# A change to a kernel

A Trainium2 kernel in raw Bass. Each change is traced through the code before it is run; then its result is given, and at the end why.

## The inputs

From the reference program:

~~~python
kernel_name = 'mk_gnn_preln_d2_gnn_r8_c8ffa0'
~~~

The reference program's inputs, by name, type and shape:

~~~text
x: float32 [12500, 256]
src: int32 [200000]
dst: int32 [200000]
edge_attr_64: float32 [200000, 64]
L0_gnn_W1: float32 [256, 256]
L0_gnn_al1: float32 [4, 64]
L0_gnn_ar1: float32 [4, 64]
L0_gnn_W2: float32 [256, 256]
L0_gnn_al2: float32 [4, 64]
L0_gnn_ar2: float32 [4, 64]
L1_gnn_W1: float32 [64, 256]
L1_gnn_b1: float32 [256]
L1_gnn_W2: float32 [256, 256]
L1_gnn_b2: float32 [256]
L1_gnn_U1: float32 [512, 256]
L1_gnn_c1: float32 [256]
L1_gnn_U2: float32 [256, 256]
L1_gnn_c2: float32 [256]
~~~

## The kernel

This version passes the check below. Parts that the changes do not touch are left out, as marked.

~~~python
from contextlib import ExitStack
import concourse.bass as bass
from concourse import mybir
P = 128
F = 256
H = 4
D = F // H
HW = D + 1
ROW = H * HW
NR = 64
U = 16
R = H * U
G4 = 4
# ... lines 14 to 16 left out
BANKS = 4
# ... lines 18 to 26 left out
        self.eng, self.sem, self.n = eng, sem, 0
    def run(self, ins):
        self.n += 1
        ins.then_inc(self.sem, 1)
        self.eng.wait_ge(self.sem, self.n)
class LoopLinked:
    def __init__(self, eng, sem, turn, per):
        self.eng, self.sem, self.turn, self.per, self.n = eng, sem, turn, per, 0
    def run(self, ins):
        self.n += 1
        assert self.n <= self.per
        ins.then_inc(self.sem, 1)
        self.eng.wait_ge(self.sem, self.turn * self.per + self.n)
# ... lines 40 to 42 left out
        self.NT = -(-n // P)
        self.EB = -(-e // P)
        self.LAST = n - (self.NT - 1) * P
# ... lines 46 to 51 left out
def allocators(nc, ctx, phase):
# ... lines 53 to 59 left out
    def lasting(name):
        return outer[0].enter_context(nc.semaphore(f"{phase}_{name}"))
    made = []
    sem.made, sem.lasting = made, lasting
# ... lines 64 to 73 left out
def constants(nc, K):
    with ExitStack() as ctx:
        sb, ps, sem = allocators(nc, ctx, "constants")
        col_i, row_i, head_i, fill = (sb(n, s, I32) for n, s in
                                ((("col_i", [P, P])), ("row_i", [P, 1]), ("head_i", [H, R]), ("fill", [R, 2])))
        iotas, linked = sem("iotas"), sem("dve_linked")
# ... lines 80 to 106 left out
def pad_edges(nc, S, K, M, src, dst, attr):
    EB, E = S.EB, S.E
    tail = EB * P - E
    with ExitStack() as ctx:
        sb, ps, sem = allocators(nc, ctx, "pad")
        nodes = sb("nodes", [1, 2, P + 1], I32)
# ... lines 113 to 118 left out
        nodes_up, padded, loaded, falls_up, summed, linked = (sem(n) for n in (
# ... lines 120 to 140 left out
        def _(pool):
            pool.memset(nodes[:, 0, :], S.NT * P - 1).then_inc(nodes_up, 1)
            pool.memset(nodes[:, 1, :], 0).then_inc(nodes_up, 1)
# ... lines 144 to 148 left out
        def _(dve):
            link = Linked(dve, linked)
            dve.memset(zeros[:, :], 0.0).then_inc(zeros_up, 1)
            dve.wait_ge(loaded, 32)
# ... lines 153 to 156 left out
def sort_edges(nc, S, K, M, attr):
    EB, E = S.EB, S.E
    with ExitStack() as ctx:
        sb, ps, sem = allocators(nc, ctx, "sort")
# ... lines 161 to 176 left out
        before = sb("before", [P, P])
# ... lines 178 to 180 left out
        numbered, loaded, split, resorted, stored, which_free, which_up, moved_up, attr_stored, linked = (sem(n) for n in (
            "numbered", "loaded", "split", "resorted", "stored", "which_free", "which_up", "moved_up", "attr_stored", "dve_linked"))
        gathered = sem.lasting("gathered")
# ... lines 184 to 186 left out
        scattered = [sem.lasting(f"scattered{d}") for d in range(2)]
        passed = sem("passed")
        block = phase_block(nc, ctx, sem)
        def where_unsorted(eng, name, body):
# ... lines 191 to 194 left out
            eng.sem_inc(passed, 1)
        @block.sync
        def _(sp):
            def body():
                line = lambda t: t.rearrange("(p c) -> p c", p=P)
                sp.dma_start(dst_s[:, :], line(M.dst_e)).then_inc(loaded, 16)
                sp.dma_start(src_s[:, :], line(M.src_e)).then_inc(loaded, 16)
                sp.wait_ge(scattered[0], 16 * EB)
                sp.dma_start(record[:, :, :], M.record[0].rearrange("(c p) f -> p c f", p=P)).then_inc(loaded, 16)
                sp.wait_ge(scattered[1], 16 * EB)
                sp.dma_start(record[:, :, :], M.record[1].rearrange("(p c) f -> p c f", p=P)).then_inc(loaded, 16)
                sp.wait_ge(resorted, 1)
                sp.dma_start(line(M.dst_e), dst_s[:, :]).then_inc(stored, 16)
                sp.dma_start(line(M.src_e), src_s[:, :]).then_inc(stored, 16)
                sp.wait_ge(stored, 32)
                sp.wait_ge(M.attr_up, 32)
                rows = M.attr.rearrange("(p c) f -> p c f", p=P)
                with sp.Fori(0, EB) as c:
                    sp.wait_ge(moved_up, c + 1)
                    sp.dma_start(rows[:, bass.ds(c, 1), :], moved[:, :].unsqueeze(1)).then_inc(attr_stored, 16)
                    sp.wait_ge(attr_stored, c * 16 + 16)
                    sp.sem_inc(which_free, 1)
            where_unsorted(sp, "sp", body)
        @block.gpsimd
        def _(pool):
            def body():
                pool.iota(number[:, :], [[1, EB]], base=0, channel_multiplier=EB).then_inc(numbered, 1)
                for d in range(2):
                    with pool.Fori(0, EB) as c:
# ... lines 224 to 227 left out
                        pool.sem_inc(sent_free[d], 1)
                with pool.Fori(0, EB) as c:
                    hold(pool, which_up, c + 1, passed)
                    pool.indirect_dma_start(moved[:, :], None, attr, bass.IndirectOffsetOnAxis(which[:, :], 0)).then_inc(gathered, 16)
                    pool.wait_ge(gathered, c * 16 + 16)
                    pool.sem_inc(moved_up, 1)
# ... lines 234 to 246 left out
        def _(dve):
            def body():
                link = Linked(dve, linked)
                link.run(dve.tensor_scalar(before[:, :], K.col[:, :], K.row[:, 0:1], None, ALU.is_gt))
                dve.wait_ge(loaded, 32)
# ... lines 252 to 256 left out
                for d in range(2):
                    if d:
                        dve.wait_ge(loaded, 48)
# ... lines 260 to 264 left out
                    with dve.Fori(0, EB) as c:
                        each = LoopLinked(dve, count_linked[d], c, 1)
                        each.run(dve.scalar_tensor_tensor(counts[:, :], K.col[:, :], digit[:, bass.ds(c, 1)], counts[:, :],
                                                          ALU.is_equal, ALU.add))
                    dve.sem_inc(counts_up[d], 1)
# ... lines 270 to 273 left out
                    dve.sem_inc(sent_free[d], 1)
                    with dve.Fori(0, EB) as c:
                        each = LoopLinked(dve, rank_linked[d], c, 4)
                        dve.tensor_scalar(hot[:, :], K.col[:, :], digit[:, bass.ds(c, 1)], None, ALU.is_equal).then_inc(hot_up[d], 1)
                        dve.wait_ge(ranked[d], c + 1)
                        each.run(dve.tensor_tensor(place[:, :], before_p[:, :], base[:, :], ALU.add))
                        each.run(dve.tensor_tensor(own[:, :], place[:, :], hot[:, :], ALU.mult))
                        each.run(dve.tensor_reduce(place_f[:, :], own[:, :], AX.X, ALU.add))
                        each.run(dve.tensor_tensor(base[:, :], base[:, :], chunk_p[:, :], ALU.add))
                        dve.wait_ge(sent_free[d], c + 1)
                        dve.tensor_copy(sent[:, :].unsqueeze(1), record[:, bass.ds(c, 1), :])
                        dve.tensor_copy(place_i[:, :], place_f[:, :]).then_inc(sent_up[d], 1)
                dve.wait_ge(loaded, 64)
# ... lines 287 to 289 left out
                dve.sem_inc(which_free, 1)
                with dve.Fori(0, EB) as c:
                    dve.wait_ge(which_free, c + 1)
                    dve.tensor_copy(which[:, :], number[:, bass.ds(c, 1)]).then_inc(which_up, 1)
            where_unsorted(dve, "dve", body)
def visit_tables(nc, S, K, M):
    EB, V, NC, NT, E = S.EB, S.V, S.NC, S.NT, S.E
    W = EB + 1
    CH = 512
    with ExitStack() as ctx:
        sb, ps, sem = allocators(nc, ctx, "visits")
# ... lines 301 to 331 left out
        turned = ps("turned", [P, 2, 512])
        got = sem.lasting("rows_got")
        (numbered, loaded, linked, rows_up, broad, lists, local_up, turned_up, kept, prevs,
         stored, cols, edges_in) = (sem(n) for n in (
             "numbered", "ends_loaded", "dve_linked", "rows_up", "broad", "lists", "local_up",
             "turned_up", "turned_kept", "prevs", "stored", "tables_up", "broad_up"))
        chunks = [(a, min(CH, W - a)) for a in range(0, W, CH)]
        turns = [(which, c, min(4, NC - c)) for which in range(2) for c in range(0, NC, 4)]
        block = phase_block(nc, ctx, sem)
        @block.sync
        def _(sp):
            blocks = M.dst_e.rearrange("(o b e) -> o b e", e=P, o=1)
            sp.dma_start(ends[:, 0, :].unsqueeze(2), blocks[:, :, 0:1], allow_slow_non_contiguous=True).then_inc(loaded, 16)
            sp.dma_start(ends[:, 1, :].unsqueeze(2), blocks[:, :, P - 1:P], allow_slow_non_contiguous=True).then_inc(loaded, 16)
            sp.wait_ge(local_up, 1)
            sp.dma_start(M.dst_v[1:1 + V * P].rearrange("(c p e) -> p c e", p=P, e=P), dst_f[:, :, :]).then_inc(stored, 16)
            sp.wait_ge(lists, 1)
            sp.dma_start(M.dst_v[0:1].rearrange("(a b) -> a b", a=1), until[0:1, 0:1]).then_inc(stored, 16)
            sp.wait_ge(stored, 32)
# ... lines 351 to 353 left out
            sp.dma_start(by_visit(M.tile), tile_i[:, :].unsqueeze(2), allow_slow_non_contiguous=True).then_inc(stored, 16)
            sp.dma_start(by_visit(M.block), block_i[:, :].unsqueeze(2), allow_slow_non_contiguous=True).then_inc(stored, 16)
            sp.wait_ge(local_up, 3)
            sp.dma_start(M.local_row.rearrange("(c p e) -> p c e", p=P, e=P), local_h[:, :, :]).then_inc(stored, 16)
            sp.wait_ge(kept, len(turns))
            sp.dma_start(M.local_col, local_t[:, :]).then_inc(stored, 16)
            sp.dma_start(M.src_col, src_t[:, :]).then_inc(stored, 16)
            sp.wait_ge(cols, 1)
            sp.dma_start(M.apart.rearrange("(c p e) -> p c e", p=P, e=P), same[:, :, :]).then_inc(stored, 16)
            sp.dma_start(by_visit(M.alike), alike[:, :].unsqueeze(2), allow_slow_non_contiguous=True).then_inc(stored, 16)
            sp.dma_start(by_visit(M.whole), whole[:, :].unsqueeze(2), allow_slow_non_contiguous=True).then_inc(stored, 16)
            sp.dma_start(by_visit(M.goes_on), same0[:, :].unsqueeze(2), allow_slow_non_contiguous=True).then_inc(stored, 16)
            sp.wait_ge(stored, 32 + 9 * 16)
        @block.tensor
        def _(pe):
            pe.wait_ge(rows_up, 1)
            for n, (a, w) in enumerate(chunks * 2):
                row = until if n < len(chunks) else skip
                if n >= 2:
                    pe.wait_ge(broad, n - 1)
                pe.matmul(bcast[:, n % 2, 0:w], K.ones[0:1, :], row[0:1, a:a + w], start=True, stop=True).then_inc(edges_in, 1)
            pe.wait_ge(local_up, 3)
            for n, (which, c, w) in enumerate(turns):
                if n >= 2:
                    pe.wait_ge(kept, n - 1)
                for k in range(w):
                    mm = pe.transpose(turned[:, n % 2, k * P:k * P + P], (src_f if which else local)[:, c + k, :], K.ident[:, :])
                mm.then_inc(turned_up, 1)
        @block.gpsimd
        def _(pool):
            pool.iota(rows_d[:, 0, 0:NC], [[P, NC]], base=0, channel_multiplier=1).then_inc(numbered, 1)
            pool.wait_ge(lists, 3)
            for table, rows in ((M.dst_e, rows_d), (M.src_e, rows_s)):
                for c in range(NC):
                    pool.indirect_dma_start(rows[:, c, :], None, table.rearrange("(b e) -> b e", e=P),
                                            bass.IndirectOffsetOnAxis(block_i[:, c:c + 1], 0)).then_inc(got, 16)
        @block.scalar
        def _(act):
            for n, (which, c, w) in enumerate(turns):
                act.wait_ge(turned_up, n + 1)
                out = (src_t if which else local_t)[:, c * P:(c + w) * P]
                act.activation(out, turned[:, n % 2, 0:w * P], ACT.Copy).then_inc(kept, 1)
        @block.vector
        def _(dve):
            link = Linked(dve, linked)
# ... lines 399 to 402 left out
            dve.wait_ge(loaded, 32)
# ... lines 404 to 408 left out
            link.run(dve.tensor_tensor_scan(until[:, 1:W], one[:, 1:W], junk[0:1, 0:EB], 0.0, ALU.mult, ALU.add))
# ... lines 410 to 413 left out
            dve.sem_inc(rows_up, 1)
# ... lines 415 to 419 left out
            dve.sem_inc(lists, 1)
            for c in range(NC):
                link.run(dve.scalar_tensor_tensor(junk[:, :], until_b[:, :], number[:, c:c + 1], ones_b[:, :],
                                                  ALU.is_le, ALU.mult, accum_out=count[:, c:c + 1]))
                link.run(dve.scalar_tensor_tensor(junk[:, :], until_b[:, :], number[:, c:c + 1], skip_b[:, :],
                                                  ALU.is_le, ALU.mult, accum_out=tile_v[:, c:c + 1]))
# ... lines 426 to 428 left out
            link.run(dve.tensor_scalar(tile_c[:, :], tile_v[:, :], NT - 1.0, None, ALU.min))
            link.run(dve.tensor_scalar(tile_m[:, :], tile_v[:, :], -float(P), None, ALU.mult))
            dve.tensor_copy(tile_i[:, :], tile_c[:, :]).then_inc(lists, 1)
            dve.wait_ge(got, 2 * NC * 16)
            dve.tensor_copy(dst_f[:, :, :], rows_d[:, :, :]).then_inc(local_up, 1)
            link.run(dve.tensor_copy(src_f[:, :, :], rows_s[:, :, :]))
            dve.wait_ge(local_up, 1)
            link.run(dve.tensor_tensor(local[:, :, :], dst_f[:, :, :], tile_m[:, :].unsqueeze(2).broadcast_to([P, NC, P]), ALU.add))
            dve.tensor_copy(local_h[:, :, :], local[:, :, :]).then_inc(local_up, 2)
            dve.wait_ge(prevs, 16)
            link.run(dve.tensor_tensor(same[:, :, :], dst_f[:, :, :], prev_f[:, :, :], ALU.is_equal))
            link.run(dve.tensor_copy(same0[:, :], same[:, :, 0]))
            link.run(dve.tensor_scalar(same[:, :, :], same[:, :, :], -1.0, BIG, ALU.add, ALU.mult))
            dve.tensor_reduce(alike[:, :], same[:, :, 1:P], AX.X, ALU.min)
            dve.tensor_reduce(whole[:, :], same[:, :, :], AX.X, ALU.min).then_inc(cols, 1)
def attention_weights(nc, K, M, W_dram, al, ar, Waug, layer):
    with ExitStack() as ctx:
        sb, ps, sem = allocators(nc, ctx, f"weights{layer}")
        w = sb("w", [P, 2, F])
        a = sb("a", [P, 2, F])
        prod = sb("prod", [P, 2, 2, F])
        loaded, linked = sem("w_loaded"), sem("dve_linked")
        block = phase_block(nc, ctx, sem)
        @block.sync
        def _(sp):
            sp.dma_start(w[:, :, :], W_dram.rearrange("(k p) f -> p k f", p=P)).then_inc(loaded, 16)
            for n, v in enumerate((al, ar)):
                row = v.rearrange("(o h) d -> o (h d)", o=1)
                sp.dma_start(a[:, n, :], row.broadcast_to([P, F])).then_inc(loaded, 16)
        @block.vector
        def _(dve):
            link = Linked(dve, linked)
            dve.wait_ge(loaded, 48)
            for k in range(2):
                row = Waug[:, k, 0:ROW].rearrange("p (h d) -> p h d", d=HW)
                dve.tensor_copy(row[:, :, 0:D], w[:, k, :].rearrange("p (h d) -> p h d", d=D))
                for n in range(2):
                    link.run(dve.tensor_tensor(prod[:, k, n, :], w[:, k, :], a[:, n, :], ALU.mult))
                    out = row[:, :, D] if n == 0 else Waug[:, k, ROW:ROW + H]
                    link.run(dve.tensor_reduce(out, prod[:, k, n, :].rearrange("p (h d) -> p h d", d=D), AX.X, ALU.add))
# ... lines 469 to 479 stand in the diff
def half(g, p):
    return g // 2 if isinstance(g, int) else (g - p) // 2
def tiles_of(table, tile, n):
    return table[bass.ds(tile * P, n * P), :].rearrange("(k p) f -> p k f", p=P)
# ... lines 484 to 489 stand in the diff
    with ExitStack() as ctx:
        sb, ps, sem = allocators(nc, ctx, "project1" if first else "project2")
        xin = sb("xin", [P, 2, G4, F]) if first else None
        stats = sb("stats", [P, 2, G4, nc.vector.BN_STATS_DIM])
        mv = sb("mv", [P, 2, G4, 2])
        den = sb("den", [P, 2, G4, H])
        dev = sb("dev", [P, 2, G4])
        scale = sb("scale", [P, 2, G4])
        shift = sb("shift", [P, 2, G4])
        low = sb("low", [P, 2, G4, F])
        h = sb("h", [P, 2, G4, F])
        hT = sb("hT", [P, 2, G4, F])
        row = sb("row", [P, 2, G4, ROW])
        er = sb("er", [P, NT, H])
# ... lines 504 to 516 stand in the diff
            def group(tile, g, p, n, rows):
                sp.wait_ge(used, g + 1)
                if rows != P:
                    sp.wait_ge(cleared, 1)
                load_tiles(sp, xin, p, x, tile, n, rows, loaded[p])
            if first:
# ... lines 523 to 537 stand in the diff
                pe.wait_ge(hT_up, T + 3)
                pe.wait_ge(kept, T + 1)
                for c in range(2):
                    mm = pe.matmul(psF[:, k, 0:ROW + H], hT[:, p, k, c * P:c * P + P], Waug[:, c, :],
                                   start=(c == 0), stop=(c == 1))
                mm.then_inc(products, 1)
# ... lines 544 to 550 stand in the diff
                    mm.then_inc(turned, 1)
                    if k:
                        product(T - 1, p, k - 1)
                product(tile + n - 1, p, n - 1)
            nodes.run(pe, group)
        @block.scalar
        def _(act):
# ... lines 558 to 627 stand in the diff
            link.run(dve.tensor_tensor(rest[:, :, :], er[:, :, :], er3[:, :, 0, :], ALU.subtract))
            link.run(dve.tensor_copy(er3[:, :, 1, :], rest[:, :, :]))
            link.run(dve.tensor_tensor(er3[:, :, 2, :], rest[:, :, :], er3[:, :, 1, :], ALU.subtract))
def attend(nc, S, K, M, er3, acc, layer):
    NI = S.NI
    TABLES = 9
    with ExitStack() as ctx:
        sb, ps, sem = allocators(nc, ctx, f"attend{layer}")
        G = sb("G", [P, 2, U, ROW])
        hot = sb("hot", [P, 2, U, P])
        hotT = sb("hotT", [P, U, P], BF16)
        index = sb("index", [P, 2, U], I32)
        local_b = sb("local_b", [P, 2, U * P], BF16)
        local_c = sb("local_c", [P, 2, U])
        apart = sb("apart", [R, 2, P + 1])
        whole = sb("whole", [H, 2, U])
        alike = sb("alike", [H, 2, U])
        goes_on = sb("goes_on", [H, 2, U + 1])
        tile_r = sb("tile_r", [1, S.V], I32)
        el = sb("el", [P, R])
        er = sb("er", [P, R])
        run = sb("run", [R, P])
        top = sb("top", [R, P])
        ends = sb("ends", [R, 2, U])
        last = sb("last", [H, 1])
        carry = sb("carry", [H, U + 1])
        back = sb("back", [H, U + 1])
        around = sb("around", [H, 2, U])
        through = sb("through", [H, 2, U])
        spread = sb("spread", [R, 2, U])
        start = sb("start", [R, 2])
        low = sb("low", [P, R])
        high = sb("high", [P, R])
        low2 = sb("low2", [P, R])
        high2 = sb("high2", [P, R])
        diff = sb("diff", [P, R])
        old = sb("old", [1, 3, H])
        shrink = sb("shrink", [1, 2 * H])
        first_n = sb("first_n", [P, 1])
        other = sb("other", [P, H])
        same = sb("same", [P, H])
        keep = sb("keep", [P, 2, H])
# ... lines 670 to 678 left out
        gathered = [sem.lasting(f"gathered{p}") for p in range(2)]
        (tiles_up, el_up, hotT_up, hot_up, el_turned, er_up, ends_up, ends_in, around_up, start_in, top_up, top_turned,
         diff_up, weights_up, shrink_up, shrunk_up, keep_in, keep_up, weighed, summed, added, linked) = (sem(n) for n in (
             "tiles_up", "el_up", "hotT_up", "hot_up", "el_turned", "er_up", "ends_up", "ends_in", "around_up", "start_in",
             "top_up", "top_turned", "diff_up", "weights_up", "shrink_up", "shrunk_up", "keep_in", "keep_up", "weighed",
             "summed", "added", "dve_linked"))
# ... lines 685 to 688 left out
        def el_of(p):
            return G[:, p, :, :].rearrange("p u (h d) -> p h u d", d=HW)[:, :, :, D]
        @block.sync
        def _(sp):
            def tables(i, p):
                v = i * U
                sp.dma_start(index[:, p, :], M.src_col[:, bass.ds(v, U)]).then_inc(index_up[p], 16)
                row = M.local_row[bass.ds(v * P, U * P)].rearrange("(o n) -> o n", o=1)
                sp.dma_start(local_b[:, p, :], row.broadcast_to([P, U * P])).then_inc(tables_up[p], 16)
                sp.dma_start(local_c[:, p, :], M.local_col[:, bass.ds(v, U)]).then_inc(tables_up[p], 16)
                rows = M.apart[bass.ds(v * P, U * P)].rearrange("(u e) -> u e", e=P)
                for h in range(H):
                    sp.dma_start(apart[h * U:h * U + U, p, 0:P], rows).then_inc(tables_up[p], 16)
                for out, table, w in ((whole, M.whole, U), (alike, M.alike, U), (goes_on, M.goes_on, U + 1)):
                    line = table[bass.ds(v, w)].rearrange("(o n) -> o n", o=1)
                    sp.dma_start(out[:, p, :], line.broadcast_to([H, w])).then_inc(tables_up[p], 16)
# ... lines 705 to 707 left out
            with sp.Fori(0, NI // 2) as j:
# ... lines 709 to 719 left out
        def _(pool):
            def gather(j, p, before=None):
                hold(pool, index_up[p], j * 16 + 16, passed_pool)
                for u in range(U):
                    if before is not None and u % 2 == 0:
                        hold(pool, summed, before * U + u + 2, passed_pool)
                    pool.indirect_dma_start(G[:, p, u, :], None, M.table, bass.IndirectOffsetOnAxis(index[:, p, u:u + 1], 0))\
# ... lines 727 to 729 left out
            with pool.Fori(0, NI // 2) as j:
# ... lines 731 to 735 left out
        def _(pe):
            regs = [pe.alloc_register(f"pe{layer}_tile{u}") for u in range(U)]
            parts = er3.rearrange("p t k h -> p (t k h)")
            def prepare(i, p):
                pe.load(regs, tile_r[0:1, bass.ds(i * U, U)])
# ... lines 741 to 744 left out
                for u in range(U):
                    t = pe.snap(regs[u], min_val=0, max_val=S.NT - 1)
                    mm = pe.matmul(psE[:, u * 3 * H:u * 3 * H + 3 * H], hotT[:, u, :], parts[:, bass.ds(t * (3 * H), 3 * H)],
# ... lines 748 to 763 left out
            def sums(i, p, u):
                pe.wait_ge(weighed, i * U + u + 1)
                pe.wait_ge(added, i * U + u + 1)
                pe.matmul(psP[:, u % BANKS, 0:ROW], hot[:, p, u, :], G[:, p, u, :], start=True, stop=True).then_inc(summed, 1)
# ... lines 768 to 772 left out
            with pe.Fori(0, NI // 2) as j:
                for p in range(2):
# ... lines 775 to 777 left out
                    for u in range(U):
                        sums(i, p, u)
# ... lines 780 to 784 left out
        def _(act):
            def weights(i, p):
                act.wait_ge(diff_up, i + 1)
                act.activation(shrink[:, 0:H], old[:, 2, :], ACT.Exp).then_inc(shrink_up, 1)
                act.activation(el_of(p), diff[:, :].rearrange("p (h u) -> p h u", h=H), ACT.Exp).then_inc(weights_up, 1)
            weights(0, 0)
            with act.Fori(0, NI // 2) as j:
                for p in range(2):
                    i = j * 2 + p
                    act.wait_ge(weights_up, i + 1)
                    for u in range(U):
                        for h in range(H):
                            row = G[:, p, u, h * HW:h * HW + D]
                            ins = act.activation(row, row, ACT.Copy, scale=G[:, p, u, h * HW + D:h * HW + HW])
                        ins.then_inc(weighed, 1)
# ... lines 800 to 802 left out
        def _(dve):
            regs = [dve.alloc_register(f"dve{layer}_tile{u}") for u in range(U)]
            LINKS = 16
            def prepare(i, p, j):
                link = LoopLinked(dve, linked, i, LINKS)
                by_head = lambda t: t.rearrange("p (h u) -> p h u", h=H)
                dve.wait_ge(tables_up[p], j * (16 * TABLES) + 16 * TABLES)
                dve.tensor_scalar(hotT[:, :, :].rearrange("p u e -> p (u e)"), local_b[:, p, :], K.row[:, 0:1], None, ALU.is_equal)\
                    .then_inc(hotT_up, 1)
                link.run(dve.tensor_scalar(through[:, 0, :], goes_on[:, p, 1:U + 1], -1.0, BIG, ALU.add, ALU.mult))
# ... lines 813 to 821 left out
                dve.tensor_scalar(ends[:, 1, :], K.visit_of[:, :], top[:, 0:1], None, ALU.mult).then_inc(ends_up, 1)
# ... lines 823 to 829 left out
                dve.tensor_tensor(around[:, 1, :], through[:, 0, :], back[:, 1:U + 1], ALU.add).then_inc(around_up, 1)
# ... lines 831 to 852 left out
                for n in range(2):
                    half_of = slice(n * (U // 2), (n + 1) * (U // 2))
                    dve.tensor_tensor(hot[:, p, half_of, :], K.col[:, :].unsqueeze(1).broadcast_to([P, U // 2, P]),
                                      local_c[:, p, half_of].unsqueeze(2).broadcast_to([P, U // 2, P]), ALU.is_equal).then_inc(hot_up, 1)
# ... lines 857 to 859 left out
                dve.tensor_scalar(shrink[:, 0:H], shrink[:, 0:H], goes_on[0:1, p, 0:1], None, ALU.mult).then_inc(shrunk_up, 1)
# ... lines 861 to 865 left out
                dve.scalar_tensor_tensor(keep[:, p, :], other[:, :], 1.0, same[:, :], ALU.add, ALU.add).then_inc(keep_up, 1)
                assert link.n == LINKS, link.n
                yield
            def add(i, p, u):
# ... lines 870 to 874 left out
                if u == 0:
                    for h in range(H):
                        s = acc[:, bass.ds(t * ROW + h * HW, HW)]
                        ins = dve.scalar_tensor_tensor(s, s, keep[:, p, h:h + 1], psP[:, u % BANKS, h * HW:h * HW + HW],
                                                       ALU.mult, ALU.add)
                else:
                    s = acc[:, bass.ds(t * ROW, ROW)]
                    ins = dve.tensor_tensor(s, s, psP[:, u % BANKS, 0:ROW], ALU.add)
                ins.then_inc(added, 1)
# ... lines 884 to 887 left out
            dve.memset(acc[:, :], 0.0).then_inc(added, CREDIT)
# ... lines 889 to 904 left out
def renew_nodes(nc, S, K, M, x, acc):
    nodes = Nodes(S)
    with ExitStack() as ctx:
        sb, ps, sem = allocators(nc, ctx, "renew")
        xin = sb("xin", [P, 2, G4, F])
        hin = sb("hin", [P, 2, G4, F])
        r = sb("r", [P, 2, G4, F])
        low = sb("low", [P, 2, G4, F])
        h = sb("h", [P, 2, G4, F])
        xh = sb("xh", [P, 2, G4, F])
        stats = sb("stats", [P, 2, G4, nc.vector.BN_STATS_DIM])
        mv = sb("mv", [P, 2, G4, 2])
        den = sb("den", [P, 2, G4, H])
        dev = sb("dev", [P, 2, G4])
        scale = sb("scale", [P, 2, G4])
        shift = sb("shift", [P, 2, G4])
        used, moments, devs, scales, h_up, low_up, exp_up, xh_up, out_free, linked, cleared = (sem(n) for n in (
            "inputs_used", "moments", "devs", "scales", "h_up", "low_up", "exp_up", "xh_up", "out_free", "dve_linked", "cleared"))
        passed = sem("passed")
        loaded = [sem("loaded0"), sem("loaded1")]
        stored = [sem.lasting("stored0"), sem.lasting("stored1")]
        block = phase_block(nc, ctx, sem)
        @block.sync
        def _(sp):
            def group(tile, g, p, n, rows):
                sp.wait_ge(used, g + 1)
                if rows != P:
                    sp.wait_ge(cleared, 1)
                load_tiles(sp, xin, p, x, tile, n, rows, loaded[p])
                sp.dma_start(hin[:, p, 0:n, :], tiles_of(M.h2, tile, n)).then_inc(loaded[p], 16)
            nodes.run(sp, group)
        @block.gpsimd
        def _(pool):
            def group(tile, g, p, n, rows):
                pool.wait_ge(xh_up, tile + n)
                pool.wait_ge(h_up, tile + n)
                pool.dma_start(tiles_of(M.h3, tile, n), h[:, p, 0:n, :]).then_inc(stored[p], 16)
                pool.dma_start(tiles_of(M.xh, tile, n), xh[:, p, 0:n, :]).then_inc(stored[p], 16)
                pool.wait_ge(stored[p], half(g, p) * 32 + 32)
                pool.sem_inc(out_free, 1)
            nodes.run(pool, group)
        @block.scalar
        def _(act):
            def group(tile, g, p, n, rows):
                for k in range(n):
                    act.wait_ge(low_up, tile + k + 1)
                    act.activation(low[:, p, k, :], low[:, p, k, :], ACT.Exp).then_inc(exp_up, 1)
                act.wait_ge(moments, g + 1)
                act.activation(dev[:, p, 0:n], mv[:, p, 0:n, 1], ACT.Sqrt, bias=K.eps[:, 0:1]).then_inc(devs, 1)
                act.wait_ge(scales, g + 1)
                act.wait_ge(out_free, g + 1)
                for k in range(n):
                    act.activation(h[:, p, k, :], r[:, p, k, :], ACT.Relu, bias=shift[:, p, k:k + 1],
                                   scale=scale[:, p, k:k + 1]).then_inc(h_up, 1)
            nodes.run(act, group)
        @block.vector
        def _(dve):
            dve.sem_inc(used, 2)
            dve.sem_inc(out_free, 2)
            per = 4 * G4 + 4
            def group(tile, g, p, n, rows):
                link = LoopLinked(dve, linked, g, per)
                if rows != P:
                    dve.wait_ge(used, g + 1)
                    dve.memset(xin[:, p, n - 1, :], 0.0).then_inc(cleared, 1)
                dve.wait_ge(loaded[p], half(g, p) * 48 + 48)
                for k in range(n):
                    a = acc[:, bass.ds((tile + k) * ROW, ROW)].rearrange("p (h d) -> p h d", d=HW)
                    rk = r[:, p, k, :].rearrange("p (h d) -> p h d", d=D)
                    link.run(dve.tensor_scalar(den[:, p, k, :], a[:, :, D], 1e-30, None, ALU.max))
                    link.run(dve.reciprocal(den[:, p, k, :], den[:, p, k, :]))
                    link.run(dve.tensor_tensor(rk, a[:, :, 0:D], den[:, p, k, :].unsqueeze(2).broadcast_to([P, H, D]), ALU.mult))
                    link.run(dve.tensor_tensor(r[:, p, k, :], r[:, p, k, :], hin[:, p, k, :], ALU.add))
                    dve.tensor_scalar(low[:, p, k, :], r[:, p, k, :], 0.0, None, ALU.min).then_inc(low_up, 1)
                    ins = dve.scalar_tensor_tensor(r[:, p, k, :], r[:, p, k, :], 0.0, xin[:, p, k, :], ALU.max, ALU.add)
                link.run(ins)
                for k in range(n):
                    dve.wait_ge(exp_up, tile + k + 1)
                    ins = dve.scalar_tensor_tensor(r[:, p, k, :], low[:, p, k, :], -1.0, r[:, p, k, :], ALU.add, ALU.add)
                link.run(ins)
                dve.sem_inc(used, 1)
                for k in range(n):
                    ins = dve.bn_stats(stats[:, p, k, :], r[:, p, k, :])
                link.run(ins)
                dve.sem_inc(passed, 1)
                for k in range(n):
                    ins = dve.bn_aggr(mv[:, p, k, :], stats[:, p, k, :])
                ins.then_inc(moments, 1)
                dve.wait_ge(devs, g + 1)
                link.run(dve.reciprocal(scale[:, p, 0:n], dev[:, p, 0:n]))
                dve.scalar_tensor_tensor(shift[:, p, 0:n], mv[:, p, 0:n, 0], -1.0, scale[:, p, 0:n], ALU.mult, ALU.mult)\
                    .then_inc(scales, 1)
                dve.wait_ge(out_free, g + 1)
                for k in range(n):
                    dve.wait_ge(h_up, tile + k + 1)
                    dve.tensor_tensor(xh[:, p, k, :], r[:, p, k, :], h[:, p, k, :], ALU.add).then_inc(xh_up, 1)
# ... lines 1001 to 1012 left out
def split_exactly(dve, link, high, low, rest, x, done=None):
    link.run(dve.tensor_scalar(rest.bitcast(I32), x.bitcast(I32), -4096, None, ALU.bitwise_and))
    dve.tensor_copy(high, rest)
    ins = dve.tensor_tensor(low, x, rest, ALU.subtract)
# ... lines 1017 to 1020 left out
def pass_messages(nc, S, K, M, attr, W1_d, b1_d, W2_d, b2_d, acc):
    NI = S.NI
    Q = 4
    with ExitStack() as ctx:
        sb, ps, sem = allocators(nc, ctx, "messages")
        G = sb("G", [P, 2, U, F])
# ... lines 1027 to 1109 left out
        def _(pe):
# ... lines 1111 to 1118 left out
            def first(q):
                pe.wait_ge(rbfT_up, q + 1)
                if not (isinstance(q, int) and q == 0):
                    pe.wait_ge(hidden_up, 2 * q)
                for m in range(2):
                    for n in range(2):
                        mm = pe.matmul(psH[:, m, :], W1_part[:, n, m * P:m * P + P], rbfT[:, :],
                                       start=(n == 0), stop=(n == 1))
                    mm.then_inc(hidden_in, 1)
            def second(q, c, s):
                if c == 0:
                    pe.wait_ge(hidden_up, 2 * q + 2)
                pe.wait_ge(gate_up, 2 * q + c + 1)
                for k in range(2):
                    out = psG[:, c, k * F:k * F + F]
                    e = (c * 2 + k) * P
                    pe.matmul(out, K.ones3[:, :], b2_3[:, :], start=True, stop=False)
                    for m in range(2):
                        mm = pe.matmul(out, hidden[:, s % 2, m, e:e + P], W2[:, m, :], start=False, stop=(m == 1))
                mm.then_inc(gate_in, 1)
            def sums(q, p, s, c):
# ... lines 1140 to 1185 left out
        def _(dve):
# ... lines 1187 to 1195 left out
            def halve(q, p, s, j):
# ... lines 1197 to 1203 left out
                high, low = (halves[:, s % 2, :, n, :] for n in range(2))
# ... lines 1205 to 1240 left out
            with dve.Fori(0, NI // 2) as j:
                for p in range(2):
                    i = j * 2 + p
                    dve.load(regs, tile_r[0:1, bass.ds(i * U, U)])
                    for s in range(U // Q):
                        q = j * (2 * U // Q) + (p * (U // Q) + s)
                        def at(ahead):
                            k = p * (U // Q) + s + ahead
                            return k // (U // Q) % 2, k % (U // Q), j + 1 if k >= 2 * (U // Q) else j
# ... lines 1250 to 1261 left out
def finish_nodes(nc, S, K, M, U1_d, c1_d, U2_d, c2_d, acc, out):
    nodes = Nodes(S)
    with ExitStack() as ctx:
        sb, ps, sem = allocators(nc, ctx, "finish")
# ... lines 1266 to 1281 left out
        (weights_up, ready, agg_up, turned, both_up, hidden_in, hidden_up, products, res_up, out_free, in_free, linked) = (
            sem(n) for n in ("weights_up", "ready", "agg_up", "turned", "both_up", "hidden_in", "hidden_up", "products", "res_up",
                             "out_free", "in_free", "dve_linked"))
        both_free = sem("both_free")
        loaded = [sem("loaded0"), sem("loaded1")]
        stored = [sem.lasting("stored0"), sem.lasting("stored1")]
        block = phase_block(nc, ctx, sem)
        @block.sync
        def _(sp):
# ... lines 1291 to 1295 left out
            def group(tile, g, p, n, rows):
                sp.wait_ge(in_free, g + 1)
                sp.dma_start(hin[:, p, 0:n, :], tiles_of(M.h3, tile, n)).then_inc(loaded[p], 16)
                sp.dma_start(xh[:, p, 0:n, :], tiles_of(M.xh, tile, n)).then_inc(loaded[p], 16)
            nodes.run(sp, group)
        @block.gpsimd
        def _(pool):
            def group(tile, g, p, n, rows):
                pool.wait_ge(res_up, tile + n + 2)
                pool.sem_inc(in_free, 1)
                pool.dma_start(tiles_of(out, tile, n - 1), res[:, p, 0:n - 1, :]).then_inc(stored[p], 16)
                pool.dma_start(out[bass.ds((tile + n - 1) * P, rows), :], res[0:rows, p, n - 1, :]).then_inc(stored[p], 16)
                pool.wait_ge(stored[p], half(g, p) * 32 + 32)
                pool.sem_inc(out_free, 1)
            nodes.run(pool, group)
        @block.tensor
        def _(pe):
            pe.wait_ge(ready, 1)
            def turn(T, p, k):
                pe.wait_ge(agg_up, T + 1)
                pe.wait_ge(both_up, T + 1)
                for c in range(4):
                    rows = hin if c < 2 else agg
                    mm = pe.transpose(psT[:, k % 2, c * P:c * P + P], rows[:, p, k, c % 2 * P:c % 2 * P + P], K.ident[:, :])
                mm.then_inc(turned, 1)
            def first(T, k):
                pe.wait_ge(both_up, T + 3)
                pe.wait_ge(hidden_up, T + 1)
                for m in range(2):
                    for c in range(4):
                        mm = pe.matmul(psH[:, k % 2, m * P:m * P + P], U1[:, c, m * P:m * P + P], both[:, k % 2, c, :],
                                       start=(c == 0), stop=(c == 3))
                mm.then_inc(hidden_in, 1)
                pe.wait_ge(hidden_in, T + 1)
                pe.sem_inc(both_free, 1)
            def second(T, k):
                pe.wait_ge(hidden_up, T + 3)
                pe.wait_ge(res_up, T + 1)
                pe.matmul(psO[:, k % 2, 0:F], K.ones3[:, :], c2_3[:, :], start=True, stop=False)
                for m in range(2):
                    mm = pe.matmul(psO[:, k % 2, 0:F], act1[:, k % 2, m, :], U2[:, m, :], start=False, stop=(m == 1))
                mm.then_inc(products, 1)
            def group(tile, g, p, n, rows):
                pe.wait_ge(loaded[p], half(g, p) * 32 + 32)
                turn(tile, p, 0)
                for k in range(n):
                    if k + 1 < n:
                        turn(tile + k + 1, p, k + 1)
                    first(tile + k, k)
                    if k:
                        second(tile + k - 1, k - 1)
                second(tile + n - 1, n - 1)
            nodes.run(pe, group)
        @block.scalar
        def _(act):
            act.sem_inc(hidden_up, 2)
            act.wait_ge(weights_up, 64)
            def group(tile, g, p, n, rows):
                for k in range(n):
                    T = tile + k
                    act.wait_ge(hidden_in, T + 1)
                    for m in range(2):
                        ins = act.activation(act1[:, k % 2, m, :], psH[:, k % 2, m * P:m * P + P], ACT.Silu, bias=c1[:, m:m + 1])
                    ins.then_inc(hidden_up, 1)
            nodes.run(act, group)
        @block.vector
        def _(dve):
# ... lines 1363 to 1371 left out
            def group(tile, g, p, n, rows):
                dve.wait_ge(out_free, g + 1)
                for k in range(n):
                    dve.tensor_scalar(agg[:, p, k, :], acc[:, bass.ds((tile + k) * F, F)], 0.5, None, ALU.mult).then_inc(agg_up, 1)
                dve.wait_ge(loaded[p], half(g, p) * 32 + 32)
                for k in range(n + 1):
                    if k < n:
                        dve.wait_ge(turned, tile + k + 1)
                        dve.wait_ge(both_free, tile + k + 1)
                        dve.tensor_copy(both[:, k % 2, :, :], psT[:, k % 2, :].rearrange("p (c e) -> p c e", c=4)).then_inc(both_up, 1)
                    if k:
                        dve.wait_ge(products, tile + k)
                        dve.tensor_tensor(res[:, p, k - 1, :], psO[:, k % 2 ^ 1, 0:F], xh[:, p, k - 1, :], ALU.add).then_inc(res_up, 1)
            nodes.run(dve, group)
class Memory:
    def __init__(self, nc, S):
        def dram(name, shape, dt=F32):
            return nc.dram_tensor(name, shape, dt).ap()
        V = S.V
# ... lines 1391 to 1403 left out
        self.table = dram("table", (S.NT * P, ROW))
        self.h2 = dram("h2", (S.NT * P, F))
# ... lines 1406 to 1411 left out
def build(nc, x, src, dst, attr, W1, al1, ar1, W2, al2, ar2, V1, b1, V2, b2, U1, c1, U2, c2, out):
    S = Sizes(x.shape[0], src.shape[0])
    M = Memory(nc, S)
    with ExitStack() as ctx:
        outer[0] = ctx
        sb, _, sem = allocators(nc, ctx, "all")
        K = Patterns()
        K.col = sb("col", [P, P])
        K.row = sb("rown", [P, 1])
# ... lines 1421 to 1432 left out
        M.zeros = sb("zeros", [S.EB * P - S.E, NR])
        M.attr_up = sem("attributes_up")
# ... lines 1435 to 1439 left out
        acc = sb("acc", [P, S.NT * ROW])
# ... lines 1441 to 1467 left out
~~~

## The check

Each version is built for the chip and then run in the instruction-level simulator with its race detector on. The run must end, and the outputs must be finite and agree with the reference within bounds. A version can fail by a data race, a semaphore race, a deadlock, NaN or inf, wrong values, a read of memory that it has not written, or a refusal by the build. The simulator fills memory that was never written with NaN and refuses most reads of bytes that still belong to an earlier tile.

## Change 1, to the kernel above

~~~diff
--- before.py
+++ after.py
@@ -469,11 +469,32 @@
 class Nodes:
     def __init__(self, S):
         self.S, self.turns = S, (S.NT - 2) // (2 * G4)
+        self.last = (S.NT - 2, 2 * self.turns, 0, 2, S.LAST)
+    def at(self, j, k):
+        return j * (2 * G4) + k * G4, j * 2 + k, k % 2, G4, P
     def run(self, eng, group):
         with eng.Fori(0, self.turns) as j:
-            for p in range(2):
-                group(j * (2 * G4) + p * G4, j * 2 + p, p, G4, P)
-        group(self.S.NT - 2, 2 * self.turns, 0, 2, self.S.LAST)
+            for k in range(2):
+                group(*self.at(j, k))
+        group(*self.last)
+    def skewed(self, eng, stages):
+        stages = [stages[n] if n < len(stages) else lambda *_: None for n in range(3)]
+        first, second, third = stages
+        first(*self.at(0, 0))
+        first(*self.at(0, 1))
+        second(*self.at(0, 0))
+        with eng.Fori(0, self.turns - 1) as j:
+            for k in range(2):
+                first(*self.at(j, k + 2))
+                third(*self.at(j, k))
+                second(*self.at(j, k + 1))
+        j = self.turns - 1
+        first(*self.last)
+        third(*self.at(j, 0))
+        second(*self.at(j, 1))
+        third(*self.at(j, 1))
+        second(*self.last)
+        third(*self.last)
 def hold(eng, sem, value, passed):
     eng.wait_ge(sem, value)
     eng.sem_inc(passed, 1)
@@ -484,6 +505,8 @@
 def load_tiles(eng, buf, p, table, tile, n, rows, done):
     eng.dma_start(buf[:, p, 0:n - 1, :], tiles_of(table, tile, n - 1)).then_inc(done, 16)
     eng.dma_start(buf[0:rows, p, n - 1, :], table[bass.ds((tile + n - 1) * P, rows), :]).then_inc(done, 16)
+def by_tile_and_head(acc, tile, n):
+    return acc[:, bass.ds(tile * ROW, n * ROW)].rearrange("p (k h d) -> p k h d", h=H, d=HW)
 def project_nodes(nc, S, K, M, first, x, Waug, er3, acc):
     NT = S.NT
     nodes = Nodes(S)
@@ -504,13 +527,14 @@
         rest = sb("rest", [P, NT, H])
         psT = ps("psT", [P, 2, 512])
         psF = ps("psF", [P, G4, 512])
-        (used, moments, devs, scales, h_up, low_up, exp_up, turned, hT_up, products, kept, out_free,
+        (used, moments, devs, scales, h_up, low_up, exp_up, turned, hT_up, products, kept, h_free, row_free,
          linked, cleared) = (sem(n) for n in (
              "x_used", "moments", "devs", "scales", "h_up", "low_up", "exp_up", "turned", "hT_up",
-             "products", "rows_kept", "out_free", "dve_linked", "cleared"))
+             "products", "rows_kept", "h_free", "row_free", "dve_linked", "cleared"))
         split, passed = sem("split"), sem("passed")
         loaded = [sem("loaded0"), sem("loaded1")]
-        stored = [sem.lasting("stored0"), sem.lasting("stored1")]
+        h_stored, row_stored = ([sem.lasting(f"{n}_stored{p}") for p in range(2)] for n in ("h", "row"))
+        TURNED = 2 * G4
         block = phase_block(nc, ctx, sem)
         @block.sync
         def _(sp):
@@ -523,15 +547,19 @@
                 nodes.run(sp, group)
         @block.gpsimd
         def _(pool):
-            def group(tile, g, p, n, rows):
+            def output(tile, g, p, n, rows):
+                if not first:
+                    pool.wait_ge(h_up, g + 1)
+                    pool.dma_start(tiles_of(M.h2, tile, n), h[:, p, 0:n, :]).then_inc(h_stored[p], 16)
+            def table(tile, g, p, n, rows):
                 pool.wait_ge(kept, tile + n + G4)
-                pool.dma_start(tiles_of(M.table, tile, n), row[:, p, 0:n, :]).then_inc(stored[p], 16)
+                pool.dma_start(tiles_of(M.table, tile, n), row[:, p, 0:n, :]).then_inc(row_stored[p], 16)
+                pool.wait_ge(row_stored[p], half(g, p) * 16 + 16)
+                pool.sem_inc(row_free, 1)
                 if not first:
-                    pool.dma_start(tiles_of(M.h2, tile, n), h[:, p, 0:n, :]).then_inc(stored[p], 16)
-                each = 16 if first else 32
-                pool.wait_ge(stored[p], half(g, p) * each + each)
-                pool.sem_inc(out_free, 1)
-            nodes.run(pool, group)
+                    pool.wait_ge(h_stored[p], half(g, p) * 16 + 16)
+                    pool.sem_inc(h_free, 1)
+            nodes.skewed(pool, [output, table])
         @block.tensor
         def _(pe):
             def product(T, p, k):
@@ -544,7 +572,7 @@
             def group(tile, g, p, n, rows):
                 for k in range(n):
                     T = tile + k
-                    pe.wait_ge(h_up, T + 1)
+                    pe.wait_ge(h_up, tile + k + 1 if first else g + 1)
                     pe.wait_ge(hT_up, T + 1)
                     for c in range(2):
                         mm = pe.transpose(psT[:, k % 2, c * P:c * P + P], h[:, p, k, c * P:c * P + P], K.ident[:, :])
@@ -558,70 +586,72 @@
             act.sem_inc(hT_up, 2)
             if first:
                 act.sem_inc(used, 2)
-            def group(tile, g, p, n, rows):
+            def front(tile, g, p, n, rows):
                 if first:
                     act.wait_ge(moments, g + 1)
                     act.activation(dev[:, p, 0:n], mv[:, p, 0:n, 1], ACT.Sqrt, bias=K.eps[:, 0:1]).then_inc(devs, 1)
                     act.wait_ge(scales, g + 1)
-                    act.wait_ge(out_free, g + 1)
+                    act.wait_ge(turned, tile + (TURNED - G4))
                     for k in range(n):
                         act.activation(h[:, p, k, :], xin[:, p, k, :], ACT.Relu, bias=shift[:, p, k:k + 1],
                                        scale=scale[:, p, k:k + 1]).then_inc(h_up, 1)
                     act.wait_ge(h_up, tile + n)
                     act.sem_inc(used, 1)
                 else:
-                    for k in range(n):
-                        act.wait_ge(low_up, tile + k + 1)
-                        act.activation(low[:, p, k, :], low[:, p, k, :], ACT.Exp).then_inc(exp_up, 1)
+                    act.wait_ge(low_up, g + 1)
+                    act.activation(low[:, p, 0:n, :], low[:, p, 0:n, :], ACT.Exp).then_inc(exp_up, 1)
+            def back(tile, g, p, n, rows):
                 for k in range(n):
-                    act.wait_ge(turned, tile + k + 1)
+                    act.wait_ge(turned, tile + k + (1 + TURNED))
                     act.activation(hT[:, p, k, :], psT[:, k % 2, 0:F], ACT.Copy).then_inc(hT_up, 1)
-            nodes.run(act, group)
+            nodes.skewed(act, [front, back])
         @block.vector
         def _(dve):
             dve.sem_inc(kept, G4)
-            dve.sem_inc(out_free, 2)
-            per = 2 if first else 4 * G4
-            def group(tile, g, p, n, rows):
+            dve.sem_inc(turned, TURNED)
+            dve.sem_inc(h_free, 2)
+            dve.sem_inc(row_free, 2)
+            per = 2 if first else 3
+            def normal(tile, g, p, n, rows):
                 link = LoopLinked(dve, linked, g, per)
-                if first:
-                    if rows != P:
-                        dve.wait_ge(used, g + 1)
-                        dve.memset(xin[:, p, n - 1, :], 0.0).then_inc(cleared, 1)
-                    dve.wait_ge(loaded[p], half(g, p) * 32 + 32)
-                    for k in range(n):
-                        ins = dve.bn_stats(stats[:, p, k, :], xin[:, p, k, :])
-                    link.run(ins)
-                    dve.sem_inc(passed, 1)
-                    for k in range(n):
-                        ins = dve.bn_aggr(mv[:, p, k, :], stats[:, p, k, :])
-                    ins.then_inc(moments, 1)
-                    dve.wait_ge(devs, g + 1)
-                    dve.wait_ge(moments, g + 1)
-                    link.run(dve.reciprocal(scale[:, p, 0:n], dev[:, p, 0:n]))
-                    dve.scalar_tensor_tensor(shift[:, p, 0:n], mv[:, p, 0:n, 0], -1.0, scale[:, p, 0:n], ALU.mult, ALU.mult)\
-                        .then_inc(scales, 1)
-                else:
-                    dve.wait_ge(out_free, g + 1)
-                    for k in range(n):
-                        a = acc[:, bass.ds((tile + k) * ROW, ROW)].rearrange("p (h d) -> p h d", d=HW)
-                        hk = h[:, p, k, :].rearrange("p (h d) -> p h d", d=D)
-                        link.run(dve.tensor_scalar(den[:, p, k, :], a[:, :, D], 1e-30, None, ALU.max))
-                        link.run(dve.reciprocal(den[:, p, k, :], den[:, p, k, :]))
-                        link.run(dve.tensor_tensor(hk, a[:, :, 0:D], den[:, p, k, :].unsqueeze(2).broadcast_to([P, H, D]), ALU.mult))
-                        dve.tensor_scalar(low[:, p, k, :], h[:, p, k, :], 0.0, None, ALU.min).then_inc(low_up, 1)
-                        link.run(dve.tensor_scalar(h[:, p, k, :], h[:, p, k, :], 0.0, None, ALU.max))
-                    for k in range(n):
-                        dve.wait_ge(exp_up, tile + k + 1)
-                        dve.scalar_tensor_tensor(h[:, p, k, :], low[:, p, k, :], -1.0, h[:, p, k, :], ALU.add, ALU.add)\
-                            .then_inc(h_up, 1)
-                if first:
-                    dve.wait_ge(out_free, g + 1)
+                if rows != P:
+                    dve.wait_ge(used, g + 1)
+                    dve.memset(xin[:, p, n - 1, :], 0.0).then_inc(cleared, 1)
+                dve.wait_ge(loaded[p], half(g, p) * 32 + 32)
+                for k in range(n):
+                    ins = dve.bn_stats(stats[:, p, k, :], xin[:, p, k, :])
+                link.run(ins)
+                dve.sem_inc(passed, 1)
+                for k in range(n):
+                    ins = dve.bn_aggr(mv[:, p, k, :], stats[:, p, k, :])
+                ins.then_inc(moments, 1)
+                dve.wait_ge(devs, g + 1)
+                dve.wait_ge(moments, g + 1)
+                link.run(dve.reciprocal(scale[:, p, 0:n], dev[:, p, 0:n]))
+                dve.scalar_tensor_tensor(shift[:, p, 0:n], mv[:, p, 0:n, 0], -1.0, scale[:, p, 0:n], ALU.mult, ALU.mult)\
+                    .then_inc(scales, 1)
+            def mean(tile, g, p, n, rows):
+                link = LoopLinked(dve, linked, g, per)
+                dve.wait_ge(h_free, g + 1)
+                sums = by_tile_and_head(acc, tile, n)
+                link.run(dve.tensor_scalar(den[:, p, 0:n, :], sums[:, :, :, D], 1e-30, None, ALU.max))
+                link.run(dve.reciprocal(den[:, p, 0:n, :], den[:, p, 0:n, :]))
+                link.run(dve.tensor_tensor(h[:, p, 0:n, :].rearrange("p k (h d) -> p k h d", d=D), sums[:, :, :, 0:D],
+                                           den[:, p, 0:n, :].unsqueeze(3).broadcast_to([P, n, H, D]), ALU.mult))
+                dve.tensor_scalar(low[:, p, 0:n, :], h[:, p, 0:n, :], 0.0, None, ALU.min).then_inc(low_up, 1)
+            def elu(tile, g, p, n, rows):
+                dve.wait_ge(exp_up, g + 1)
+                dve.scalar_tensor_tensor(h[:, p, 0:n, :], low[:, p, 0:n, :], -1.0, h[:, p, 0:n, :], ALU.add, ALU.max).then_inc(h_up, 1)
+            def keep(tile, g, p, n, rows):
+                dve.wait_ge(row_free, g + 1)
                 for k in range(n):
                     dve.wait_ge(products, tile + k + 1)
                     dve.tensor_copy(er[:, bass.ds(tile + k, 1), :], psF[:, k, ROW:ROW + H].unsqueeze(1))
                     dve.tensor_copy(row[:, p, k, :], psF[:, k, 0:ROW]).then_inc(kept, 1)
-            nodes.run(dve, group)
+            if first:
+                nodes.skewed(dve, [normal, keep])
+            else:
+                nodes.skewed(dve, [mean, elu, keep])
             dve.wait_ge(kept, NT + G4)
             link = Linked(dve, split)
             link.run(dve.tensor_copy(er3[:, :, 0, :], er[:, :, :]))
~~~

### Trace

1. The hunks in order.
   - Hunk 1: `Nodes` gains `at`, `last` and `skewed`, which reorders up to three stages per engine.
   - Hunk 2: `by_tile_and_head` views `acc` as [P, n, H, HW].
   - Hunk 3: `out_free` becomes `h_free` and `row_free`. `stored` becomes `h_stored` and `row_stored`. `TURNED = 8` appears.
   - Hunk 4: the pool work splits into `output` (h2 store) and `table` (table store, then the frees).
   - Hunk 5: PE's `h_up` wait depends on `first`.
   - Hunk 6: the scalar group splits into `front` and `back`, with `turned` offset by 8. The vector group splits into `normal`/`keep` or `mean`/`elu`/`keep`, working whole groups. The buffers touched include h, low, den, row, er, hT, psT and psF.

2. Order made by `skewed`, with at(j, k) giving tile 8j+4k, g = 2j+k, p = k%2.
   - The prologue is first(0), first(1), second(0).
   - Loop trip j=0: first(2), third(0), second(1), first(3), third(1), second(2).
   - A middle trip, j=1: first(4), third(2), second(3), first(5), third(3), second(4).
   - The last trip, j=turns-2, ends with first(2·turns-1), third(2·turns-3), second(2·turns-2).
   - The tail is first(last), third(2·turns-2), second(2·turns-1), third(2·turns-1), second(last), third(last).
   - Each group gets each stage once, in order, and `last` has tile NT-2 = 4g. Coverage is complete.

3. `half` under the new arguments. For at(j, 3), g = 2j+3 and p = 1, so (g-p)//2 = j+1. For at(j, 2) it is also j+1. The waits `half(g, p) * 16 + 16` count the stores of one parity with one DMA each, so the totals match.

4. Does the credit in `turned` protect h in the first projection? DVE runs `dve.sem_inc(turned, TURNED)`, and PE adds one per tile. `front` waits for `tile + (TURNED - G4)`.
   - g=0 waits for 4 and g=1 for 8, both met by the credit.
   - g=2 waits for 12, so tiles 0 to 3 have been transposed before h[p=0] is overwritten.
   - `back` waits for `tile + k + (1 + TURNED)`, 9 for tile 0, which is exactly its own transpose.
   - PE cannot raise `turned` before `h_up`, which depends on DVE work issued after the credit. No other increment can stand in for it.

5. Can the first projection stall? DVE runs normal(0), normal(1), keep(0), normal(2), keep(1). ACT runs front(0), front(1), back(0), front(2), back(1).
   - keep(0) needs `products` 1 to 4, which need hT_up up to 6, so back(0). That follows front(1), which needs `scales` 2 from normal(1). All of this is already issued.
   - front(2) needs `moments` 3 from normal(2), after keep(0), and `turned` 12, reached once back(0) releases psT.
   - keep(2) waits row_free 3, given by table(0), which waits kept 0+4+4 = 8. The credit is 4 and keep(0) adds 4. keep(0) is ahead of keep(2) on DVE, so this closes.
   - `used` 3 for load(2) comes after front(0). The first projection runs through.

6. Links and reused statistics. `normal` makes two `link.run` calls with per = 2, and `mean` makes three with per = 3, so the thresholds g·per+n line up. scale and shift of g are written after `devs` g+1, which ACT raises only after front(g-2) waited `h_up >= tile + n`. No stale overwrite appears.

7. Arithmetic of the new `elu`. max(exp(min(h,0)) - 1, h) gives h for positive h, since the left side is 0, and exp(h)-1 for negative h, since exp(h)-1 ≥ h. It equals the removed two-step form. The operands `sums` and `den` are SBUF views whose (k, h) steps merge (k step 260 = 4·65), so no unusual pattern arises.

8. Is h in the second projection held long enough, and who frees it? `mean` begins with `dve.wait_ge(h_free, g + 1)`. The increments are `dve.sem_inc(h_free, 2)` and, at the end of `table`, `pool.sem_inc(h_free, 1)`. `table` itself begins with `pool.wait_ge(kept, tile + n + G4)`. The protection is strong: after table(g), the store has landed and every transpose of g is done. Safety holds. Whether the increment can come in time remains open.

9. The second projection on DVE is `nodes.skewed(dve, [mean, elu, keep])`, so its queue is mean(0), mean(1), elu(0), mean(2), keep(0), elu(1), and so on.
   - mean(0) needs h_free 1 and mean(1) needs 2, both from the credit of 2.
   - elu(0) needs `exp_up` 1, which ACT gives in front(0) after `low_up` 1. Then h_up = 1, PE transposes tiles 0 to 3, ACT's back(0) copies them (after front(1), for which low_up = 2 already stands), and `products` reaches 4.
   - mean(2) is at(0, 2): g = 2, p = 0, so it waits `h_free >= 3`. One pool increment is needed, and the first can only come from table(0).

10. Can table(0) run before mean(2) passes? Pool's queue is output(0), output(1), table(0).
   - output(0) needs h_up 1, which is met.
   - output(1) waits `h_up >= 2`, raised only by elu(1), which sits behind mean(2) on DVE. Pool is therefore already stopped there.
   - Were it past that, table(0) waits `kept >= 0 + 4 + 4 = 8`. `kept` holds the credit `dve.sem_inc(kept, G4)` = 4, and the other four come from `dve.tensor_copy(row[...]).then_inc(kept, 1)` inside keep(0). keep(0) is issued after mean(2) on the same vector queue.

11. Is there any way out of the circle? DVE waits at mean(2) for h_free 3. Pool needs h_up 2 and kept 8, both from DVE instructions behind that wait. The Trainium skill states that the VectorE queue is strict FIFO, so keep(0) and elu(1) cannot overtake the wait. No other printed line increments `h_free` or `kept` in this phase. The tail likewise puts first(last), g = 2·turns, before third(2·turns-2). Two h buffers cannot carry a mean that runs two groups ahead of keep. This is a hang on every schedule.

12. Remaining places. `per` and the row buffers stand as closed above. `low` of g=2 would overwrite data read by elu(0) earlier on DVE, with links in between. hT reuse is ordered by PE's in-order matmuls ahead of `turned`. These do not precede the hang.

13. Weighing. The first projection is expected to complete, and no build refusal is visible in the new operands. The second projection is forecast to stop at mean(2), with DVE on h_free 3 and Pool on h_up 2, PE and ACT idling behind them. The fault is certain rather than timing dependent, and it comes before any wrong value could be compared. The call that sets `first` false is in lines left out, but `project2` and the `h2` readers imply it. Deadlock is the forecast.

Verdict before the run: it deadlocks (chance of passing: 3 in 100).

### Result

The version deadlocked.

~~~text
DeadlockException: Deadlock detected!
simulate(): machine quiescent with 6 timeline(s) still parked — deadlock:
  Core 0: PL waits for DVE, DVE waits for PL.
  The program has branches, so an instruction said to be still to come may never run.
  Core 0: PL is stuck at I-3746 (DMACopy, kernel.py:553): project2_h_up (Sem216) is 1 and must be >= 2. DVE I-4154 (TensorScalarPtr, kernel.py:644) would add 1, but comes 26 instructions after I-10276, where DVE is stuck; 3 more instructions would add to it.
  Core 0: DVE is stuck at I-10276 (FusedRegOps, just before kernel.py:637): project2_h_free (Sem223) is 2 and must be >= 3. PL I-3752 (EventSemaphore, just after kernel.py:556) would add 1, but comes 3 instructions after I-3746, where PL is stuck; 4 more instructions would add to it.
  Core 0: ACT is stuck at I-3984 (Activation, kernel.py:602): project2_low_up (Sem217) is 2 and must be >= 3. DVE I-4105 (TensorScalarPtr, kernel.py:641) would add 1, but comes 8 instructions after I-10276, where DVE is stuck; 2 more instructions would add to it.
  Core 0: SP is stuck at I-4300 (EventSemaphore): barrier_Pool_Activation_PE_DVE_SP_release (Sem97) is 0 and must be >= 1. PL I-4303 (EventSemaphore, just before kernel.py:71) would add 4, but comes 36 instructions after I-3746, where PL is stuck; 9 more instructions would add to it.
  ... the rest is left out
~~~

## Trying a fix

Steps 9 to 11 found this: DVE is parked in mean(2) on `project2_h_free` 2 of 3, Pool in output(1) on `project2_h_up` 1 of 2. A repair must put both elu(1) and keep(0) before mean(2); joining `elu` to `mean` does so.

~~~diff
--- before.py
+++ after.py
@@ -640,5 +640,4 @@
                                            den[:, p, 0:n, :].unsqueeze(3).broadcast_to([P, n, H, D]), ALU.mult))
                 dve.tensor_scalar(low[:, p, 0:n, :], h[:, p, 0:n, :], 0.0, None, ALU.min).then_inc(low_up, 1)
-            def elu(tile, g, p, n, rows):
                 dve.wait_ge(exp_up, g + 1)
                 dve.scalar_tensor_tensor(h[:, p, 0:n, :], low[:, p, 0:n, :], -1.0, h[:, p, 0:n, :], ALU.add, ALU.max).then_inc(h_up, 1)
@@ -652,5 +651,5 @@
                 nodes.skewed(dve, [normal, keep])
             else:
-                nodes.skewed(dve, [mean, elu, keep])
+                nodes.skewed(dve, [mean, keep])
             dve.wait_ge(kept, NT + G4)
             link = Linked(dve, split)
~~~

DVE now issues mean and elu of 0, then of 1, keep(0), then mean(2). Pool passes output(1) with `h_up` 2 and table(0) with `kept` 8, so `h_free` reaches 3. ACT issues front(g+1) before back(g), which matches, and each later trip closes likewise. Counts and link totals are unchanged. The remaining risk is a race or a wrong value in a later group that the hang hid. Chance of passing: 88 in 100.

The patched version passed the check.

The run confirms that the second projection now ends with right values; the patched version was not run on a chip. The patch cures the hang but adds more order than needed: DVE loses its third stage, so mean(g+1) no longer runs between mean(g) and elu(g). "A repair must put both elu(1) and keep(0) before mean(2)" is false: `h_free` could be raised in `output`, with mean waiting on `turned`; no run shown tested that.

## Why change 1 failed

The rule is in-order issue behind an unmet wait: an increment that a wait needs must not depend, directly or through other engines, on work queued behind that wait on its own engine. The old `run` issued all of group 0 before group 2 on each engine, so the `out_free` wait of group 2 found its increment already on the way.

A chip would hang as well: the circle lies in the code's waits, and the Trainium skill's PSUM page gives the VectorE and GpSimdE queues as strict FIFO. Chip: not run.

The trace in hindsight. Steps 9 to 11 decided it, and the result bears them out.

One sentence of step 11 is false: "Two h buffers cannot carry a mean that runs two groups ahead of keep". By the code, h[p] is free once its store has landed and its four tiles are transposed, and neither needs keep(0). It was the place where `h_free` is raised, at the end of `table`, that tied h to keep. The patched version leaves that place alone and changes the order on DVE instead, so its run does not test the point.

The result bears out step 5: the first projection ran through. Step 13 inferred the call that sets `first` false, which is in left-out lines, from `project2` and the `h2` readers; `project2` in the message confirms it.

To carry over. When a loop is split into skewed stages, write each engine's new queue for the first groups and check that no buffer-free increment depends, directly or through another engine, on a stage queued behind the wait it feeds. If the increment is moved earlier instead, list the readers its old position covered, here the PE transposes, and see that another wait covers them.
